# A change to a kernel

A Trainium2 kernel in raw Bass. Each change is traced through the code before it is run; then its result is given, and at the end why.

## The inputs

From the reference program:

~~~python
kernel_name = 'mk_gnn_resnorm_d4_gnn_r32_e7ddc2'
~~~

The reference program's inputs, by name, type and shape:

~~~text
x: float32 [3125, 96]
src: int32 [50000]
dst: int32 [50000]
edge_attr_32: float32 [50000, 32]
edge_weight: float32 [50000]
L1_gnn_W0: float32 [2, 96, 96]
L1_gnn_b0: float32 [2, 96]
L1_gnn_W1: float32 [2, 96, 96]
L1_gnn_b1: float32 [2, 96]
L1_gnn_W2: float32 [2, 192, 96]
L1_gnn_b2: float32 [2, 96]
L3_gnn_W1_msg: float32 [96, 96]
L3_gnn_W1_edge: float32 [32, 96]
L3_gnn_W1_root: float32 [96, 96]
L3_gnn_b1: float32 [96]
L3_gnn_W2_msg: float32 [96, 96]
L3_gnn_W2_edge: float32 [32, 96]
L3_gnn_W2_root: float32 [96, 96]
L3_gnn_b2: float32 [96]
~~~

## The kernel

This version passes the check below. Parts that the changes do not touch are left out, as marked.

~~~python
from contextlib import ExitStack, contextmanager
import concourse.bass as bass
from concourse import mybir
F32 = mybir.dt.float32
F16 = mybir.dt.float16
BF16 = mybir.dt.bfloat16
I32 = mybir.dt.int32
ALU = mybir.AluOpType
ACT = mybir.ActivationFunctionType
AX = mybir.AxisListType
RMAX = bass.bass_isa.ReduceOp.max
P = 128
N, D, E, DE = 3125, 96, 50000, 32
NB = -(-N // P)
NP = NB * P
TURN = 28
# ... lines 17 to 19 left out
NW = -(-N // (2 * W)) * 2
MORE = -(-T // 8) * 8
CHAINS = 2
STEP = MORE // CHAINS
# ... lines 24 to 28 left out
LANES = 4
# ... lines 30 to 33 left out
GROUP = 4
GROUPS = [(a, min(GROUP, NB - a)) for a in range(0, NB, GROUP)]
NG = len(GROUPS)
ENDS = 5
NEND = NB // ENDS
ROOTS_SAGE = 1 + NEND
# ... lines 40 to 51 left out
BY_ACT = (1, 4, 7, 10, 13, 16, 19, 22)
LIMBS = 4
# ... lines 54 to 57 left out
BY_DVE = tuple(b for b in range(NB) if b not in BY_ACT)
SPLIT_B = 13
EPS = 1e-5
# ... lines 61 to 64 left out
    def sem(name):
        used.append(nc.alloc_semaphore(f"{name}_{tag}"))
        return used[-1]
# ... lines 68 to 75 left out
        self.eng, self.sem, self.n = eng, sem, 0
# ... lines 77 to 80 left out
def carver(at):
    flat, at_byte = at.rearrange("p i n -> p (i n)"), [0]
    def take(name, shape, dtype):
# ... lines 84 to 90 left out
        part = flat[0:shape[0], start:start + count * size // 2]
        part = part if dtype == F16 else part.bitcast(dtype)
# ... lines 93 to 96 left out
def blocks_of(ap):
    return ap.rearrange("p (i f) -> p i f", f=D)
def bc_last(ap, n):
    return ap.unsqueeze(2).to_broadcast([ap.shape[0], ap.shape[1], n])
def square_root(nc, act, m, n, x, blk=slice(0, NB)):
    act.wait_ge(m.var_ready, n)
    nc.scalar.activation(m.sd[:, blk], x[:, blk], ACT.Sqrt).then_inc(m.root_done, 1)
def inverse_root(nc, v, do, m, n, x, blk=slice(0, NB)):
    v.wait_ge(m.root_done, n)
    do(nc.vector.reciprocal(m.sd[:, blk], m.sd[:, blk]))
    do(nc.vector.tensor_tensor(m.nt[:, blk], m.sd[:, blk], m.sd[:, blk], ALU.mult))
    do(nc.vector.tensor_tensor(m.nt[:, blk], m.nt[:, blk], x[:, blk], ALU.mult))
    do(nc.vector.tensor_scalar(m.nt[:, blk], m.nt[:, blk], -0.5, 1.5, ALU.mult, ALU.add))
    do(nc.vector.tensor_tensor(x[:, blk], m.sd[:, blk], m.nt[:, blk], ALU.mult))
def centre(nc, do, m, t, sq, blk):
    do(nc.vector.tensor_reduce(m.st1[:, blk], t[:, blk, :], AX.X, ALU.add))
    do(nc.vector.tensor_scalar(m.st1[:, blk], m.st1[:, blk], 1.0 / D, None, ALU.mult))
# ... lines 114 to 123 stand in the diff
    do(nc.vector.tensor_copy(m.kf[:], k[:, 0:1]))
    do(nc.vector.tensor_scalar(m.kf[:], m.kf[:], 40.0, None, ALU.max))
    do(nc.vector.tensor_scalar(m.kg[:], m.kf[:], -1.0, 254.0 + 13.0, ALU.mult, ALU.add))
    do(nc.vector.tensor_copy(k[:, 0:1], m.kg[:]))
    do(nc.vector.tensor_scalar(scale.bitcast(I32), k[:, 0:1], 23, None, ALU.logical_shift_left))
    do(nc.vector.tensor_scalar(m.kg[:], m.kf[:], 13.0, None, ALU.subtract))
    do(nc.vector.tensor_copy(k[:, 0:1], m.kg[:]))
    do(nc.vector.tensor_scalar(unscale.bitcast(I32), k[:, 0:1], 23, None, ALU.logical_shift_left))
def prepare(nc, m, d):
    with stage(nc, "prepare") as (c, sem):
        sb = carver(m.at[:])
# ... lines 135 to 177 left out
        offr, keys, turned = sem("offsets_read"), sem("slot_keys"), sem("keys_turned")
# ... lines 179 to 207 left out
        def _(v):
# ... lines 209 to 234 left out
            for k in range(TN):
                if k >= 2:
                    v.wait_ge(free, k - 1)
                for out, part, n in ((onehi, hi16, HIGH), (onelo, lo16, LOW)):
                    lanes = part[:, k * TURN:(k + 1) * TURN].rearrange("p (g j) -> p g j", j=LANES)
                    shape = [P, TURN // LANES, n, LANES]
# ... lines 241 to 247 left out
            nc.vector.tensor_scalar(m.dinv[:], m.deg[:], 1.0, None, ALU.add).then_inc(m.var_ready, 1)
            inverse_root(nc, v, do, m, 1, m.dinv[:])
            v.sem_inc(degs, 1)
# ... lines 251 to 339 left out
            v.wait_ge(turned, 1)
# ... lines 341 to 343 left out
        def _(a):
            a.wait_ge(iotas, 3)
            nc.scalar.activation(m.row4[:], bc_last(rowi[:, 0:KEYS], LANES), ACT.Copy).then_inc(spread4, 1)
            square_root(nc, a, m, 1, m.dinv[:])
        @b.tensor
        def _(pe):
# ... lines 350 to 375 left out
            mm.then_inc(turned, 1)
def build_counts(nc, m, d):
    with stage(nc, "build") as (c, sem):
        sb = lambda n, s, t: c.enter_context(nc.sbuf_tensor(n, s, t))
        CH, RING, LEAD, PAIRS = 2 * LANES, 3, 2, 8
        FIXED, CHUNKS = NW // CH, SLOTS // CH
# ... lines 382 to 386 left out
        cleared, largest = sem("spare_columns_cleared"), sem("largest_attribute")
        onehot, product = sem("onehot_chunks"), sem("slot_products")
        copied, added = sem("pairs_copied"), [sem("first_chain_added"), sem("second_chain_added")]
# ... lines 390 to 392 left out
        def _(g):
            nc.gpsimd.memset(m.at[:, :, NW * W:NP], 0.0).then_inc(cleared, 1)
            nc.gpsimd.partition_all_reduce(m.eall_max[:], m.emax[:], P, RMAX).then_inc(largest, 1)
            g.wait_ge(largest, 1)
# ... lines 397 to 404 left out
        def _(a):
            for n in range(SLOTS // 2):
                a.wait_ge(product, 2 * n + 2)
                pair = m.ps[:, n % 8, :].rearrange("p (a k) -> p a k", a=2)[:, :, 0:KEYS]
                if n < NW // 2:
                    nc.scalar.activation(m.at[:, :, 2 * W * n:2 * W * (n + 1)].rearrange("p i (a w) -> p i a w", w=W),
                                         pair.rearrange("p a (i w) -> p i a w", w=W), ACT.Copy).then_inc(copied, 1)
# ... lines 412 to 418 left out
        def _(v):
            nc.vector.memset(blank[:], 0.0).then_inc(emptied, 1)
            def lanes_of(table, q):
                if q < FIXED:
                    return table[:, CH * q:CH * (q + 1)].rearrange("p (h j) -> p h j", h=2)
                at = LANES * (q - FIXED)
                return table[:, NW:SLOTS].rearrange("p (h j) -> p h j", h=CHAINS)[:, :, at:at + LANES]
            def onehots(q):
                if q >= RING:
                    v.wait_ge(product, CH * (q - RING + 1))
                for out, table, n in ((onekey, m.keyT, KEYS), (oneplace, m.lowT, P)):
                    lanes = lanes_of(table, q).unsqueeze(2).to_broadcast([P, 2, n, LANES])
                    iota = m.row4[:, 0:n, :].unsqueeze(1).to_broadcast([P, 2, n, LANES])
                    made = nc.vector.tensor_tensor(out[:, q % RING], lanes, iota, ALU.is_equal)
                made.then_inc(onehot, 1)
# ... lines 434 to 439 left out
            for j in range(STEP):
                if j % LANES == 0 and FIXED + LEAD + j // LANES < CHUNKS:
                    onehots(FIXED + LEAD + j // LANES)
                if j % CH == 0:
                    n = min(CH, STEP - j)
                    for x in range(CHAINS):
                        at = NW + x * STEP + j
# ... lines 447 to 473 left out
def count_product(nc, m, parts, blk, bank, before=None):
# ... lines 475 to 480 left out
def appnp(nc, m, d):
    with stage(nc, "l0") as (c, sem):
        sb = lambda n, s, t: c.enter_context(nc.sbuf_tensor(n, s, t))
        parts = m.parts
# ... lines 485 to 488 left out
        gm, ga = sb("gm", [P, 1], F32), sb("ga", [P, 1], F32)
        back = sb("back", [P, NB], F32)
        un, scl = sb("un0", [P, 1], F32), sb("scl0", [P, 1], F32)
        chain, mx, amx, ready = sem("l0_chain"), sem("g_max"), sem("g_max_all"), sem("g_parts")
        prod, taken, high = sem("l0_products"), sem("l0_product_taken"), sem("high_part")
        tmp1 = sem("l0_partial")
        deep, normed, highs = sb("squares", [P, ENDS, D], F32), sem("x_normed"), sem("x_high_parts")
# ... lines 496 to 548 left out
        def _(v):
# ... lines 550 to 587 left out
            def split_row(k, r):
# ... lines 589 to 591 left out
                nc.vector.tensor_tensor(parts[:, nxt, i, D:2 * D], t2[:, r % 2, :], parts[:, nxt, i, 0:D],
                                        ALU.subtract).then_inc(ready, 1)
            def norm_start(g):
                blk = slice(g * ENDS, (g + 1) * ENDS)
                centre(nc, do, m, g0, deep[:], blk)
                nc.vector.tensor_scalar(m.st2[:, blk], m.st2[:, blk], 1.0 / D, EPS, ALU.mult,
                                        ALU.add).then_inc(m.var_ready, 1)
# ... lines 599 to 603 left out
            def low_part(g):
                blk = slice(g * ENDS, (g + 1) * ENDS)
                v.wait_ge(normed, g + 1)
                v.wait_ge(highs, g + 1)
# ... lines 608 to 632 left out
        def _(pe):
            pe.sem_inc(taken, NBK)
            with pe.Fori(0, STEPS // 2) as k:
                for r in range(2 * NB):
                    pe.wait_ge(taken, 2 * NB * k + (r + 1))
                    before = (lambda s: pe.wait_ge(ready, 2 * NB * k + (r + s + 1))) if r % NB == 0 else None
                    count_product(nc, m, parts[:, r // NB], r % NB, r % NBK, before).then_inc(prod, 1)
def sage(nc, m, d):
    with stage(nc, "l1") as (c, sem):
        sb = lambda n, s, t: c.enter_context(nc.sbuf_tensor(n, s, t))
# ... lines 643 to 648 left out
        bias = m.w[:, 0:4 * D].rearrange("p (l s f) -> p l s f", l=2, s=2)
# ... lines 650 to 652 left out
        xT, aggT = sb("sage_xT", [D, 2, GROUP * P], F32), spare("aggT", [D, 2, P], F32)
        gmx, gm, ga = sb("gmx1", [P, NEND], F32), sb("gm1", [P, 1], F32), sb("ga1", [P, 1], F32)
        un, scl = sb("un1", [P, 1], F32), sb("scl1", [P, 1], F32)
        wl, chain, wready = sem("sage_weights"), sem("sage_chain"), sem("weights_ready")
        wturned, wtc, wprod, spread = sem("w_turned"), sem("wT_copied"), sem("w_products"), sem("b_spread")
        turned, xcp = sem("x_turned"), sem("xT_copied")
# ... lines 659 to 661 left out
        mx, amx, scales = sem("y_max"), sem("y_max_all"), sem("scale_known")
        highs, ready = sem("y_high_parts"), sem("y_parts")
# ... lines 664 to 667 left out
        def _(sp):
            for l in range(2):
                sp.dma_start(w[:, l, 0, :], d.W1[l]).then_inc(wl, 16)
                sp.dma_start(w[:, l, 1, :], d.W0[l]).then_inc(wl, 16)
                sp.dma_start(w[:, l, 2, :], d.W2[l, 0:D, :]).then_inc(wl, 16)
                sp.dma_start(w[:, l, 3, :], d.W2[l, D:2 * D, :]).then_inc(wl, 16)
                sp.dma_start(b01[:, l, 0:1], d.b1[l].rearrange("(f a) -> f a", a=1), allow_slow_non_contiguous=True).then_inc(wl, 16)
                sp.dma_start(b01[:, l, 1:2], d.b0[l].rearrange("(f a) -> f a", a=1), allow_slow_non_contiguous=True).then_inc(wl, 16)
                sp.dma_start(b2[:, l, :], d.b2[l:l + 1, :].to_broadcast([P, D])).then_inc(wl, 16)
            sp.wait_ge(wl, 14 * 16)
        @b.gpsimd
        def _(g):
            g.wait_ge(mx, 1)
            nc.gpsimd.partition_all_reduce(ga[:], gm[:], P, RMAX).then_inc(amx, 1)
        @b.scalar
        def _(a):
            for layer in range(2):
                back = 1.0 / XSCALE if layer == 0 else un[:]
                roots = ROOTS_SAGE + layer * NEND
                for i in range(NB + 4):
                    n = layer * NB + i
                    if i < NB and i % GROUP == 0:
                        h = layer * NG + i // GROUP
                        cols = GROUPS[i // GROUP][1] * P
                        a.wait_ge(turned, h + 1)
                        if h >= 2:
                            a.wait_ge(outd, layer * NB + i - GROUP if i >= 2 * GROUP else NB * layer - (GROUP - i) // GROUP)
                        nc.scalar.activation(xT[:, h % 2, 0:cols], m.ps[0:D, 3, 0:cols], ACT.Copy).then_inc(xcp, 1)
                    if i < NB:
# ... lines 697 to 699 left out
                        nc.scalar.activation(agg[:, n % 2, :], m.ps[:, n % 3, 0:D], ACT.Copy, scale=back).then_inc(half, 1)
                    if n == 0:
                        a.wait_ge(wturned, 1)
                        nc.scalar.activation(wT[:], m.ps[0:D, 6, 0:4 * D],
                                             ACT.Copy).then_inc(wtc, 1)
                    if 1 <= i <= NB:
# ... lines 706 to 708 left out
                        nc.scalar.activation(aggT[:, (n - 1) % 2, :], m.ps[0:D, 4 + (n - 1) % 2, 0:P],
                                             ACT.Copy).then_inc(aggtc, 1)
# ... lines 711 to 716 left out
                if layer == 0:
                    a.wait_ge(scales, 1)
                    for g in range(NEND):
                        nc.scalar.activation(m.parts[:, 0, ends(g), 0:D], y[:, ends(g), :], ACT.Copy,
                                             scale=scl[:]).then_inc(highs, 1)
        @b.vector
        def _(v):
            do = Chain(v, chain)
            def spread_biases():
                v.wait_ge(wl, 14 * 16)
# ... lines 727 to 730 left out
            def fold_weights():
# ... lines 732 to 738 left out
                v.sem_inc(wready, 1)
            def deviation(g):
# ... lines 741 to 746 left out
                nc.vector.scalar_tensor_tensor(m.st2[:, blk], m.st2[:, blk], 1.0 / (D - 1), m.padcol[:, blk], ALU.mult,
                                               ALU.add).then_inc(m.var_ready, 1)
            spread_biases()
            for layer in range(2):
                back = 1.0 / XSCALE if layer == 0 else un[:]
                roots = ROOTS_SAGE + layer * NEND
                for i in range(NB + 4):
# ... lines 754 to 760 left out
                    if 3 <= i <= NB + 2 and last_of(i - 3):
# ... lines 762 to 765 left out
                        if layer == 0:
                            v.sem_inc(normed, 1)
                            do(nc.vector.tensor_reduce(gmx[:, g:g + 1], y[:, blk, :].rearrange("p i f -> p (i f)"), AX.X,
                                                       ALU.max, apply_absolute_value=True))
                        else:
                            do(nc.vector.tensor_tensor(y[:, blk, :], y[:, blk, :], m.x[:, blk, :], ALU.add))
                            centre(nc, do, m, y, deep[:], blk)
                            nc.vector.tensor_scalar(m.st2[:, blk], m.st2[:, blk], 1.0 / D, EPS, ALU.mult,
                                                    ALU.add).then_inc(m.var_ready, 1)
# ... lines 775 to 779 left out
                    if 2 <= i <= NB + 1:
# ... lines 781 to 783 left out
                        nc.vector.scalar_tensor_tensor(term[:, q % 2, :], bias[:, layer, 1, :], m.deg[:, i - 2:i - 1],
                                                       bias[:, layer, 0, :], ALU.mult, ALU.add).then_inc(biased, 1)
# ... lines 786 to 792 left out
                if layer == 0:
                    nc.vector.tensor_reduce(gm[:], gmx[:], AX.X, ALU.max).then_inc(mx, 1)
                    v.wait_ge(amx, 1)
                    scale_of(nc, do, m, ga[:], scl[:], un[:])
                    v.sem_inc(scales, 1)
                    for g in range(NEND):
                        v.wait_ge(highs, g + 1)
                        nc.vector.scalar_tensor_tensor(m.parts[:, 0, ends(g), D:2 * D], y[:, ends(g), :], scl[:],
                                                       m.parts[:, 0, ends(g), 0:D], ALU.mult,
                                                       ALU.subtract).then_inc(ready, 1)
        @b.tensor
        def _(pe):
            for layer in range(2):
                src = m.x if layer == 0 else y
                for i in range(NB + 2):
                    n = layer * NB + i
                    if i < NB:
                        if i % GROUP == 0:
# ... lines 811 to 813 left out
                            if h >= 1:
                                pe.wait_ge(xcp, h)
                            for j in range(count):
                                tr = nc.tensor.transpose(m.ps[0:D, 3, j * P:(j + 1) * P], src[:, i + j, :], m.ident[:])
                            tr.then_inc(turned, 1)
# ... lines 819 to 823 left out
                        count_product(nc, m, m.parts[:, 0], i, n % 3, parts_made).then_inc(prod, 1)
                    if n == 0:
                        pe.wait_ge(wl, 14 * 16)
                        for l in range(2):
                            for s in range(2):
                                at = (2 * l + s) * D
                                tr = nc.tensor.transpose(m.ps[0:D, 6, at:at + D], w[:, l, s, :], m.ident[0:D, 0:D])
                        tr.then_inc(wturned, 1)
                    if n == 1:
                        pe.wait_ge(wtc, 1)
                        pe.wait_ge(spread, 4)
                        for l in range(2):
                            for s in range(2):
                                at = (2 * l + s) * D
# ... lines 838 to 850 left out
                    if i >= 2:
                        q, h = n - 2, layer * NG + (i - 2) // GROUP
                        off = (i - 2) % GROUP * P
                        pe.wait_ge(xcp, h + 1)
# ... lines 855 to 861 left out
def weighted_sum(nc, m, d):
    with stage(nc, "l2") as (c, sem):
        sb = lambda n, s, t: c.enter_context(nc.sbuf_tensor(n, s, t))
# ... lines 865 to 870 left out
        sums = sb("sums", [P, NB, D], F32)
# ... lines 872 to 876 left out
        eld, wl = sem("edges_loaded3"), sem("conv_weights")
        srcti, srctf = sb("srcti", [P, T], I32), sb("srctf", [P, T], F32)
        srct = sb("srct", [P, T], F16)
        stl, stm, sts = sem("sources_turned_loaded"), sem("sources_centred"), sem("sources_stored")
        rep, rowd = sem("carry_column"), sem("carry_row")
        chain, xst = sem("l2_chain"), sem("x_stored")
        fetched = [sem(f"weights_loaded_{r}") for r in range(R)]
# ... lines 884 to 889 stand in the diff
            rows = d.mt.rearrange("(k p a) -> p k a", p=P, a=NP)
            sp.dma_start(d.xt.rearrange("(i p) f -> p i f", p=P), m.x[:]).then_inc(xst, 16)
# ... lines 892 to 904 left out
        def _(g):
            g.wait_ge(xst, 16)
# ... lines 907 to 912 stand in the diff
            do = Chain(v, chain)
            v.wait_ge(eld, 16)
# ... lines 915 to 921 left out
            do(nc.vector.tensor_scalar(mcol[:], mcol[:], 1.0, BIG, ALU.subtract, ALU.mult))
            nc.vector.tensor_scalar(mrep[:], m.ones[:, 0:D], mcol[:], None, ALU.mult).then_inc(rep, 1)
            do(nc.vector.tensor_tensor(e_end[:], m.rowptr[:], m.deg[:], ALU.add))
            do(nc.vector.tensor_scalar(e_end[:], e_end[:], 1.0, 0.0, ALU.subtract, ALU.max))
            do(nc.vector.tensor_copy(m.endi[:], e_end[:]))
            def stream_of(out, x):
# ... lines 928 to 933 left out
                do(nc.vector.tensor_tensor(out[:], out[:], rem[:], ALU.subtract))
# ... lines 935 to 940 left out
            do(nc.vector.tensor_scalar(m.some[:], m.deg[:], 0.0, None, ALU.is_gt))
            v.wait_ge(stl, 16)
            do(nc.vector.tensor_copy(srctf[:], srcti[:]))
            nc.vector.tensor_scalar(srct[:], srctf[:], -float(MID), None, ALU.add).then_inc(stm, 1)
# ... lines 945 to 950 stand in the diff
            for a, n in CUTS[1::2]:
                nc.vector.tensor_copy(wide[:, a:a + n], m.ps[0:D, a // CW, 0:n]).then_inc(wided_v, 1)
            for g in range(NB // ENDS):
                blk = slice(g * ENDS, (g + 1) * ENDS)
                v.wait_ge(back, g + 1)
# ... lines 956 to 962 stand in the diff
            for k in range(2):
                a.dma_start(m.wmr[:, k, 0:D], d.Wmsg[k]).then_inc(wl, 16)
                a.dma_start(m.wmr[:, k, D:2 * D], d.Wroot[k]).then_inc(wl, 16)
                for l in range(LIMBS):
                    a.dma_start(m.we[l * DE:(l + 1) * DE, k, :], d.Wedge[k]).then_inc(wl, 16)
                a.dma_start(m.bias[:, k, :], d.bias[k].rearrange("(a f) -> a f", a=1).to_broadcast([P, D])).then_inc(wl, 16)
            a.wait_ge(whole, 1)
# ... lines 970 to 976 stand in the diff
                pe.wait_ge(fetched[k % R], 16 * (k // R) + 16)
                if k == NB:
# ... lines 979 to 987 left out
            pe.sem_inc(whole, 1)
# ... lines 989 to 997 left out
                tr.then_inc(back, 1)
class TableSems:
# ... lines 1000 to 1005 stand in the diff
            a, n = GROUPS[g]
            if ready:
                ready(a + n - 1)
            if g >= 2:
                pe.wait_ge(q.xcp, base + g - 1)
            for j in range(n):
                tr = nc.tensor.transpose(m.ps[0:D, 5 + g % 2, j * P:(j + 1) * P], x[:, a + j, :], m.ident[:])
            tr.then_inc(q.turned, 1)
        if g >= 1:
            p, (a, n) = g - 1, GROUPS[g - 1]
# ... lines 1016 to 1054 stand in the diff
        hotv, hota, gapd = sem("onehots_by_vector"), sem("onehots_by_scalar"), sem("gaps")
        used, closed, picked = sem("onehots_used"), sem("picked_terms_added"), sem("rows_picked")
        paired, seeded = sem("pairs_added"), sem("first_maximum_set")
# ... lines 1058 to 1061 left out
        cgd, res, ost = sem("carries_selected"), sem("result"), sem("out_stored")
# ... lines 1063 to 1065 left out
        by_vector, by_scalar = len(BY_DVE), len(BY_ACT)
        @b.sync
        def _(sp):
# ... lines 1069 to 1071 left out
                sp.dma_start(ea[:, k % 2, :, :], limbs[:, k * TURN:(k + 1) * TURN, :]).then_inc(eal[k % 2], 16)
            def store_run(k, h):
                a, n = STORES[h]
# ... lines 1075 to 1082 stand in the diff
                if k + 2 < TN:
                    sp.wait_ge(terms, NEG * k + NEG)
                    load_ea(k + 2)
                sp.wait_ge(ran, TURN * k + TURN)
                store_run(k, 1)
            for r in rst[0] + rst[1]:
# ... lines 1089 to 1101 stand in the diff
                    for j in range(a, a + n):
                        if j > PICKS or k >= 1:
# ... lines 1104 to 1110 left out
                        nc.gpsimd.indirect_dma_start(msg[:, k % 2, j, :], None, d.yt,
# ... lines 1112 to 1121 left out
        def _(a_):
            sources = d.srct.rearrange("(t e) -> t e", e=P)
            def load_sources(k):
                of = sources[k * TURN:k * TURN + PICKS, :]
                a_.dma_start(srcb[:, k % 2, :, :], of.unsqueeze(0).to_broadcast([P, PICKS, P])).then_inc(srcl[k % 2], 16)
            def onehots(k, blocks):
                for b in blocks:
                    n = BY_ACT.index(b)
                    a_.wait_ge(srcl[k % 2], 16 * (k // 2) + 16)
                    if k >= 1:
                        a_.wait_ge(used, NB * (k - 1) + b + 1)
                    nc.scalar.activation(gap[:], srcb[:, k % 2, :, :].rearrange("p i e -> p (i e)"), ACT.Abs,
                                         bias=m.unshift[:, b:b + 1]).then_inc(gapd, 1)
                    a_.wait_ge(gapd, by_scalar * k + n + 1)
                    nc.scalar.activation(hot[:, b, :], gap[:], ACT.Relu, bias=1.0, scale=-1.0).then_inc(hota, 1)
                    a_.wait_ge(hota, by_scalar * k + n + 1)
            def take_rows(k):
                for i in range(PBANKS):
                    a_.wait_ge(closed, PBANKS * k + i + 1)
                    if k >= 1:
                        a_.wait_ge(paired, PBANKS * (k - 1) + i + 1)
                    nc.scalar.activation(pairs[:, 2 * i:2 * i + 2, :, :].rearrange("p i a f -> p (i a f)"),
                                         m.ps[:, i, 0:4 * D], ACT.Copy).then_inc(picked, 1)
            low = [b for b in BY_ACT if b < SPLIT_B]
            high = [b for b in BY_ACT if b >= SPLIT_B]
# ... lines 1147 to 1156 stand in the diff
            take_rows(0)
            for k in range(TN):
                if k + 1 < TN:
                    onehots(k + 1, high)
                if k + 2 < TN:
                    if k + 3 < TN:
                        a_.wait_ge(hotv, by_vector * (k + 2))
                        load_sources(k + 3)
                    onehots(k + 2, low)
                if k + 1 < TN:
# ... lines 1167 to 1175 stand in the diff
            def onehots(k, blocks):
                for b in blocks:
                    v.wait_ge(srcl[k % 2], 16 * (k // 2) + 16)
                    if k >= 1:
                        v.wait_ge(used, NB * (k - 1) + b + 1)
                    nc.vector.tensor_scalar(hot[:, b, :], srcb[:, k % 2, :, :].rearrange("p i e -> p (i e)"),
# ... lines 1182 to 1210 stand in the diff
            v.wait_ge(seeded, 1)
            def add_pairs(k, i):
# ... lines 1213 to 1215 left out
            def add_terms(k, e):
# ... lines 1217 to 1219 left out
                nc.vector.tensor_tensor(msg[:, k % 2, a:a + n, :], msg[:, k % 2, a:a + n, :],
                                        blocks_of(m.ps[:, PBANKS + e % EBANKS, 0:n * D]),
                                        ALU.add).then_inc(added, 1)
            for k in range(TN):
                made = [(k + 1, b) for b in high if k + 1 < TN], [(k + 2, b) for b in low if k + 2 < TN]
                made = [x for part in made for x in part]
# ... lines 1226 to 1251 left out
            for g, (a, n) in enumerate(GROUPS):
                v.wait_ge(rd, g + 1)
                nc.vector.tensor_tensor(root[:, a:a + n, :], blocks_of(m.ps[:, 2 + g % 2, 0:n * D]),
                                        bc_mid(m.bias[:, layer, :], n), ALU.add).then_inc(rc, 1)
# ... lines 1256 to 1260 left out
            for g in range(NB // ENDS):
                blk = slice(g * ENDS, (g + 1) * ENDS)
                v.wait_ge(cgd, g + 1)
                do(nc.vector.tensor_tensor(cg[:, blk, :], blocks_of(m.ps[:, g, 0:ENDS * D]),
                                           bc_last(m.nocarry[:, blk], D), ALU.add))
            v.wait_ge(rc, NG)
            copied = 0
            for g in range(NB // ENDS):
                blk = slice(g * ENDS, (g + 1) * ENDS)
                v.wait_ge(rgd[g], 16 * ENDS)
                do(nc.vector.tensor_tensor(rg[:, blk, :], rg[:, blk, :], cg[:, blk, :], ALU.max))
                do(nc.vector.tensor_tensor(rg[:, blk, :], rg[:, blk, :], bc_last(some[:, blk], D), ALU.mult))
                do(nc.vector.tensor_tensor(rg[:, blk, :], rg[:, blk, :], root[:, blk, :], ALU.add))
                do(nc.vector.scalar_tensor_tensor(m.y[:, blk, :], rg[:, blk, :], 0.01, rg[:, blk, :], ALU.mult,
                                                  ALU.max))
# ... lines 1276 to 1298 stand in the diff
                else:
                    pe.wait_ge(hotv, by_vector * k + (BY_DVE.index(b) + 1))
                for i in range(PICKS):
                    if b == 0 and not first and i % 2 == 0:
                        pe.wait_ge(picked, PBANKS * k + (i // 2 + 1 - PBANKS))
                    at = 2 * D * (i % 2)
                    mm = nc.tensor.matmul(m.ps[:, i // 2, at:at + 2 * D], hot[:, b, i * P:(i + 1) * P], parts[:, b, :],
                                          start=(b == 0 and i % 2 == 0), stop=False, skip_group_check=True)
                mm.then_inc(used, 1)
            def close(k, odd, half):
                pe.wait_ge(eal[odd], 16 * half + 16)
                for i in range(PICKS):
                    at = 2 * D * (i % 2)
                    mm = nc.tensor.matmul(m.ps[:, i // 2, at:at + D], ea[:, odd, i, :], wl[:], start=False,
# ... lines 1313 to 1315 left out
            def edge_terms(k, odd, half, first, e):
# ... lines 1317 to 1322 left out
                for j in range(n):
                    mm = nc.tensor.matmul(m.ps[:, PBANKS + e % EBANKS, j * D:(j + 1) * D], ea[:, odd, a + j, :], wl[:],
                                          start=True, stop=True)
                mm.then_inc(terms, 1)
            def turn(k, odd, half, first, more):
                done = 0
                for e in range(NEG):
                    edge_terms(k, odd, half, first, e)
                    if more:
                        upto = -(-(e + 1) * NB // NEG)
                        for b in range(done, upto):
                            pick(k + 1, 1 - odd, half + odd, False, b)
# ... lines 1335 to 1341 stand in the diff
            close(0, 0, 0)
            turn(0, 0, 0, True, True)
# ... lines 1344 to 1351 left out
            for g, (a, n) in enumerate(GROUPS):
                if g >= 2:
                    pe.wait_ge(rc, g - 1)
                for j in range(n):
                    mm = nc.tensor.matmul(m.ps[:, 2 + g % 2, j * D:(j + 1) * D], m.xT[:, (a + j) * P:(a + j + 1) * P],
                                          m.wmr[:, layer, D:2 * D], start=True, stop=True)
# ... lines 1358 to 1361 left out
            if layer == 0:
# ... lines 1363 to 1370 left out
                pe.wait_ge(seld, NG)
            pe.wait_ge(rc, NG)
# ... lines 1373 to 1382 left out
def program(nc, x, src_s, dst_s, w_s, src_rows, dst_rows, eaT, src_t, W0, b0, W1, b1, W2, b2,
# ... lines 1384 to 1389 left out
    d.Wmsg, d.Wedge, d.Wroot, d.bias = [Wm1, Wm2], [We1, We2], [Wr1, Wr2], [c1, c2]
    d.off = dram("off", [SG * P], I32)
    d.mt = dram("weight_matrix", [MB * P * NP], F32)
    d.xt, d.yt = dram("x_table", [NP, D], F32), dram("y_table", [NP, D], F32)
    d.eas = dram("edge_limbs", [LIMBS, DE, T, P], F16)
    d.run, d.srct = dram("run_max", [EP, D], F32), dram("sources_by_tile", [EP], F16)
    with ExitStack() as c:
        sb = lambda n, s, t: c.enter_context(nc.sbuf_tensor(n, s, t))
        m = Names()
        m.ps = c.enter_context(nc.psum_tensor("ps", [P, 8, 512], F32))
        m.x = sb("x_sb", [P, NB, D], F32)
        m.row, m.row16, m.col = sb("row", [P, P], F32), sb("row16", [P, 256], F16), sb("col", [P, 1], F32)
# ... lines 1402 to 1406 left out
        m.var_ready, m.root_done = c.enter_context(nc.semaphore("variances")), c.enter_context(nc.semaphore("roots"))
        m.st1, m.st2 = sb("st1", [P, NB], F32), sb("st2", [P, NB], F32)
        m.ki, m.kf, m.kg = sb("ki", [P, 1], I32), sb("kf", [P, 1], F32), sb("kg", [P, 1], F32)
        m.emax, m.eall_max = sb("emax", [P, 1], F32), sb("emax_all", [P, 1], F32)
        m.es, m.unes = sb("ea_scale", [P, 1], F32), sb("ea_unscale", [P, 1], F32)
        m.before, m.carried = sb("before", [P, PARTS], F32), sb("carried", [P, PARTS], I32)
        with ExitStack() as with_at:
            m.at = with_at.enter_context(nc.sbuf_tensor("at", [P, NB, NP], F16))
# ... lines 1415 to 1423 left out
            m.parts = with_at.enter_context(nc.sbuf_tensor("parts", [P, 2, NB, 2 * D], F16))
# ... lines 1425 to 1433 left out
        m.xT, m.ytab = sb("xT_sb", [D, NP], F32), sb("ytab", [P, NB, D], F32)
        m.wmr, m.we = sb("w_msg_root", [D, 2, 2 * D], F32), sb("w_edge", [LIMBS * DE, 2, D], F32)
        m.bias = sb("conv_bias", [P, 2, D], F32)
# ... lines 1437 to 1443 stand in the diff
def kernel(x, src, dst, edge_attr_32, edge_weight, L1_gnn_W0, L1_gnn_b0, L1_gnn_W1, L1_gnn_b1, L1_gnn_W2,
           L1_gnn_b2, L3_gnn_W1_msg, L3_gnn_W1_edge, L3_gnn_W1_root, L3_gnn_b1, L3_gnn_W2_msg,
# ... lines 1446 to 1449 left out
    def padded(a, rows, value=0):
        a = np.asarray(a)
        out = np.full((rows,) + a.shape[1:], value, a.dtype)
        out[:a.shape[0]] = a
        return out
    s, t = padded(src, EP + P, NP - 1), padded(dst, EP + P, NP - 1)
    ea = padded(edge_attr_32, EP).reshape(P, T, DE)
# ... lines 1457 to 1476 left out
~~~

## The check

Each version is built for the chip and then run in the instruction-level simulator with its race detector on. The run must end, and the outputs must be finite and agree with the reference within bounds. A version can fail by a data race, a semaphore race, a deadlock, NaN or inf, wrong values, a read of memory that it has not written, or a refusal by the build. The simulator fills memory that was never written with NaN and refuses most reads of bytes that still belong to an earlier tile.

## Change 1, to the kernel above

~~~diff
--- before.py
+++ after.py
@@ -114,10 +114,12 @@
     do(nc.vector.tensor_tensor(t[:, blk, :], t[:, blk, :], bc_last(m.st1[:, blk], D), ALU.subtract))
     do(nc.vector.tensor_tensor(sq, t[:, blk, :], t[:, blk, :], ALU.mult))
     do(nc.vector.tensor_reduce(m.st2[:, blk], sq, AX.X, ALU.add))
-def scale_by_deviation(nc, v, do, m, out, t, n):
-    nc.vector.tensor_scalar(m.st2[:], m.st2[:], 1.0 / D, EPS, ALU.mult, ALU.add).then_inc(m.var_ready, 1)
-    inverse_root(nc, v, do, m, n, m.st2[:])
-    do(nc.vector.tensor_tensor(out[:], t[:], bc_last(m.st2[:], D), ALU.mult))
+def variance(nc, m, blk):
+    nc.vector.tensor_scalar(m.st2[:, blk], m.st2[:, blk], 1.0 / D, EPS, ALU.mult, ALU.add).then_inc(m.var_ready, 1)
+def normalise(nc, v, do, m, out, t, g, roots):
+    blk = slice(g * ENDS, (g + 1) * ENDS)
+    inverse_root(nc, v, do, m, roots + g + 1, m.st2[:], blk)
+    do(nc.vector.tensor_tensor(out[:, blk, :], t[:, blk, :], bc_last(m.st2[:, blk], D), ALU.mult))
 def scale_of(nc, do, m, big, scale, unscale):
     k = m.ki
     do(nc.vector.tensor_scalar(k[:, 0:1], big.bitcast(I32), 23, None, ALU.logical_shift_right))
@@ -884,6 +886,8 @@
         used, farg = sem("weights_used"), sem("carried_x_gathered")
         whole, wided, wided_v = sem("sums_done"), sem("sums_copied"), sem("sums_copied_v")
         back = sem("sums_turned_back")
+        bound, bounds = sb("bound", [P, 8], F32), sb("bounds", [P, 8], F32)
+        big, widest, widests = sb("largest", [P, 4], F32), sem("weight_maxima"), sem("weight_maxima_all")
         b = c.enter_context(nc.Block())
         @b.sync
         def _(sp):
@@ -907,6 +911,8 @@
             for q in range(PARTS):
                 nc.gpsimd.indirect_dma_start(far[:, q, :], None, d.xt,
                                              bass.IndirectOffsetOnAxis(m.carried[:, q:q + 1], 0)).then_inc(farg, 16)
+            g.wait_ge(widest, 1)
+            nc.gpsimd.partition_all_reduce(bounds[:], bound[:], P, RMAX).then_inc(widests, 1)
             g.wait_ge(farg, 16 * PARTS)
         @b.vector
         def _(v):
@@ -945,6 +951,27 @@
             do(nc.vector.tensor_scalar(m.shift[:], m.row[:, 0:NB], float(P), m.col[:], ALU.mult, ALU.add))
             do(nc.vector.tensor_scalar(m.shift[:], m.shift[:], -float(MID), None, ALU.add))
             do(nc.vector.tensor_scalar(m.unshift[:], m.shift[:], -1.0, None, ALU.mult))
+            v.wait_ge(wl, 144 + 32 * (LIMBS - 1))
+            do(nc.vector.memset(bound[:], 0.0))
+            for at, part in ((0, m.wmr[:, 0, 0:D]), (1, m.wmr[:, 0, D:2 * D]), (2, m.wmr[:, 1, 0:D]), (3, m.we[:, 0, :]),
+                             (4, m.we[:, 1, :]), (5, m.bias[:, 0, :])):
+                do(nc.vector.tensor_reduce(bound[0:part.shape[0], at:at + 1], part, AX.X, ALU.max,
+                                           apply_absolute_value=True))
+            v.sem_inc(widest, 1)
+            v.wait_ge(widests, 1)
+            col = lambda i: bounds[:, i:i + 1]
+            y0, y1, c1, edge = (big[:, i:i + 1] for i in range(4))
+            do(nc.vector.tensor_scalar(y0, col(0), 1.04 * D, None, ALU.mult))
+            do(nc.vector.tensor_scalar(c1, col(1), 1.04 * D, None, ALU.mult))
+            do(nc.vector.tensor_tensor(c1, c1, y0, ALU.add))
+            do(nc.vector.tensor_tensor(c1, c1, col(5), ALU.add))
+            do(nc.vector.tensor_scalar(edge, col(3), m.eall_max[:], 1.04 * DE, ALU.mult, ALU.mult))
+            do(nc.vector.tensor_tensor(c1, c1, edge, ALU.add))
+            do(nc.vector.tensor_scalar(y1, c1, col(2), 1.04 * D, ALU.mult, ALU.mult))
+            for k, y in enumerate((y0, y1)):
+                do(nc.vector.tensor_scalar(edge, col(3 + k), m.unes[:], None, ALU.mult))
+                do(nc.vector.tensor_tensor(y, y, edge, ALU.max))
+                scale_of(nc, do, m, y, m.scl[:, k:k + 1], m.un[:, k:k + 1])
             v.wait_ge(rowd, 1)
             do(nc.vector.tensor_copy(m.mrow[:], m.ps[0:D, 7, 0:P]))
             v.wait_ge(whole, 1)
@@ -956,7 +983,10 @@
                 do(nc.vector.tensor_tensor(sums[:, blk, :], blocks_of(m.ps[:, (g + 7) % 8, 0:ENDS * D]), m.x[:, blk, :],
                                            ALU.add))
                 centre(nc, do, m, sums, sq[:, blk, :], blk)
-            scale_by_deviation(nc, v, do, m, m.x, sums, ROOTS_SAGE + 3 * NEND + 1)
+                variance(nc, m, blk)
+                if g >= 1:
+                    normalise(nc, v, do, m, m.x, sums, g - 1, ROOTS_SAGE + 3 * NEND)
+            normalise(nc, v, do, m, m.x, sums, NEND - 1, ROOTS_SAGE + 3 * NEND)
         @b.scalar
         def _(a):
             a.dma_start(m.srci[:], d.src_s).then_inc(wl, 16)
@@ -970,7 +1000,8 @@
             for q, n in CUTS[0::2]:
                 nc.scalar.activation(wide[:, q:q + n], m.ps[0:D, q // CW, 0:n], ACT.Copy).then_inc(wided, 1)
             a.wait_ge(wl, 144 + 32 * (LIMBS - 1))
-            square_root(nc, a, m, ROOTS_SAGE + 3 * NEND + 1, m.st2[:])
+            for g in range(NEND):
+                square_root(nc, a, m, ROOTS_SAGE + 3 * NEND + g + 1, m.st2[:], slice(g * ENDS, (g + 1) * ENDS))
         @b.tensor
         def _(pe):
             for k in range(MB):
@@ -1000,6 +1031,7 @@
     def __init__(self, sem):
         self.turned, self.xcp = sem("x_turned"), sem("xT_copied")
         self.yd, self.yc = sem("y_product"), sem("y_copied")
+        self.high, self.low = sem("y_high_parts"), sem("y_low_parts")
 def table_products(nc, pe, m, q, x, w, base, ready=None):
     for g in range(NG + 1):
         if g < NG:
@@ -1016,39 +1048,47 @@
             pe.wait_ge(q.xcp, base + p + 1)
             if p >= 2:
                 pe.wait_ge(q.yc, base + p - 1)
+                pe.wait_ge(q.high, base + p - 1)
             for j in range(n):
                 mm = nc.tensor.matmul(m.ps[:, p % 2, j * D:(j + 1) * D], m.xT[:, (a + j) * P:(a + j + 1) * P], w,
                                       start=True, stop=True)
             mm.then_inc(q.yd, 1)
-def table_turned(nc, a_, m, q, base):
-    for g, (a, n) in enumerate(GROUPS):
-        a_.wait_ge(q.turned, base + g + 1)
-        nc.scalar.activation(m.xT[:, a * P:(a + n) * P], m.ps[0:D, 5 + g % 2, 0:n * P], ACT.Copy).then_inc(q.xcp, 1)
-def table_copy(nc, v, m, q, base, g):
+def table_turned(nc, a_, m, q, base, scl):
+    for g in range(NG + 1):
+        if g < NG:
+            a, n = GROUPS[g]
+            a_.wait_ge(q.turned, base + g + 1)
+            nc.scalar.activation(m.xT[:, a * P:(a + n) * P], m.ps[0:D, 5 + g % 2, 0:n * P], ACT.Copy).then_inc(q.xcp, 1)
+        if g >= 1:
+            a, n = GROUPS[g - 1]
+            a_.wait_ge(q.yd, base + g)
+            nc.scalar.activation(m.yparts[:, a:a + n, 0:D], blocks_of(m.ps[:, (g - 1) % 2, 0:n * D]), ACT.Copy,
+                                 scale=scl).then_inc(q.high, 1)
+def table_copy(nc, v, m, q, base, g, scl):
     a, n = GROUPS[g]
     v.wait_ge(q.yd, base + g + 1)
-    nc.vector.tensor_reduce(m.ymax[:, g:g + 1], m.ps[:, g % 2, 0:n * D], AX.X, ALU.max, apply_absolute_value=True)
-    nc.vector.tensor_copy(m.ytab[:, a:a + n, :], blocks_of(m.ps[:, g % 2, 0:n * D])).then_inc(q.yc, 1)
+    nc.vector.tensor_scalar(m.ytab[:, a:a + n, :], blocks_of(m.ps[:, g % 2, 0:n * D]), scl, None,
+                            ALU.mult).then_inc(q.yc, 1)
+    v.wait_ge(q.yc, base + g + 1)
+    v.wait_ge(q.high, base + g + 1)
+    nc.vector.tensor_tensor(m.yparts[:, a:a + n, D:2 * D], m.ytab[:, a:a + n, :], m.yparts[:, a:a + n, 0:D],
+                            ALU.subtract).then_inc(q.low, 1)
 def edge_conv(nc, m, d, layer, out):
     with stage(nc, f"conv_{layer}") as (c, sem):
         sb = lambda n, s, t: c.enter_context(nc.sbuf_tensor(n + f"_c{layer}", s, t))
-        root = sb("scaled_y_then_root", [P, NB, D], F32)
-        scaledy = root
+        root = sb("root", [P, NB, D], F32)
+        parts, scl, un = m.yparts, m.scl[:, layer:layer + 1], m.un[:, layer:layer + 1]
         ea = sb("ea", [LIMBS * DE, 2, TURN, P], F16)
         wl, wrest = sb("w_limbs", [LIMBS * DE, D], F16), sb("w_rest", [LIMBS * DE, D], F32)
         msg, pairs = sb("messages", [P, 2, TURN, D], F32), sb("picked_pairs", [P, PICKS, 2, D], F32)
         carT, carr, lastT = sb("carT", [D, P], F32), sb("carr", [P, D], F32), sb("lastT", [D, P], F32)
-        parts = sb("yparts", [P, NB, 2 * D], F16)
         hot = sb("source_onehots", [P, NB, PK], F16)
         after = carver(hot[:])
         rg, cg, qrep = after("rg", [P, NB, D], F32), after("cg", [P, NB, D], F32), after("stream_rep", [P, NB, P], F32)
         srcb, gap = sb("sources_spread", [P, 2, PICKS, P], F16), sb("source_gaps", [P, PK], F16)
-        gm, ga, wm = sb("gmc", [P, 1], F32), sb("gac", [P, 1], F32), sb("wmax", [LIMBS * DE, 1], F32)
-        un, scl = sb("unc", [P, 1], F32), sb("sclc", [P, 1], F32)
         some = sb("some_unscaled", [P, NB], F32)
         q, chain, ydone = TableSems(sem), sem("conv_chain"), sem("ends_done")
-        mx, amx, scales, scaled = sem("y_max"), sem("y_max_all"), sem("scale_known"), sem("y_scaled")
-        highs, split, wscaled = sem("y_high_parts"), sem("y_parts"), sem("edge_weights_scaled")
+        wscaled = sem("edge_weights_scaled")
         yst, eal = sem("y_stored"), [sem("ea_a"), sem("ea_b")]
         got = [[sem(f"rows_{side}_{g}_gathered") for g in range(NEG)] for side in "ab"]
         srcl = [sem("sources_a_loaded"), sem("sources_b_loaded")]
@@ -1075,8 +1115,9 @@
                 sp.dma_start(rdram[:, k * TURN + a:k * TURN + a + n, :], msg[:, k % 2, a:a + n, :]).then_inc(rst[k % 2][h], 16)
             load_ea(0)
             load_ea(1)
-            sp.wait_ge(scaled, 1)
-            sp.dma_start(d.yt.rearrange("(i p) f -> p i f", p=P), scaledy[:]).then_inc(yst, 16)
+            if layer == 0:
+                sp.wait_ge(q.yc, NG)
+            sp.dma_start(d.yt.rearrange("(i p) f -> p i f", p=P), m.ytab[:]).then_inc(yst, 16)
             for k in range(TN):
                 sp.wait_ge(ran, TURN * k + STORES[1][0] + 1)
                 store_run(k, 0)
@@ -1089,13 +1130,13 @@
                 sp.wait_ge(r, 16 * (TN // 2))
             sp.wait_ge(yst, 16)
             if layer == 1:
-                sp.wait_ge(res, 1)
-                sp.dma_start(out.rearrange("(i p) f -> p i f", p=P), m.x[:]).then_inc(ost, 16)
-                sp.wait_ge(ost, 16)
+                for g in range(NEND):
+                    blk = slice(g * ENDS, (g + 1) * ENDS)
+                    sp.wait_ge(res, g + 1)
+                    sp.dma_start(out.rearrange("(i p) f -> p i f", p=P)[:, blk, :], m.x[:, blk, :]).then_inc(ost, 16)
+                sp.wait_ge(ost, 16 * NEND)
         @b.gpsimd
         def _(g):
-            g.wait_ge(mx, 1)
-            nc.gpsimd.partition_all_reduce(ga[:], gm[:], P, RMAX).then_inc(amx, 1)
             g.wait_ge(yst, 16)
             for k in range(TN):
                 for e, (a, n) in enumerate(EGROUPS):
@@ -1147,10 +1188,8 @@
             load_sources(0)
             load_sources(1)
             if layer == 0:
-                table_turned(nc, a_, m, q, 0)
+                table_turned(nc, a_, m, q, 0, scl)
             onehots(0, BY_ACT)
-            a_.wait_ge(scales, 1)
-            nc.scalar.activation(parts[:, :, 0:D], m.ytab[:], ACT.Copy, scale=scl[:]).then_inc(highs, 1)
             a_.wait_ge(hotv, by_vector)
             load_sources(2)
             onehots(1, low)
@@ -1167,9 +1206,10 @@
                     take_rows(k + 1)
             if layer == 0:
                 nc.scalar.activation(qrep[:], bc_last(m.last_stream[:], P), ACT.Copy).then_inc(spread, 1)
-                table_turned(nc, a_, m, q, NG)
+                table_turned(nc, a_, m, q, NG, m.scl[:, 1:2])
             if layer == 1:
-                square_root(nc, a_, m, ROOTS_SAGE + 3 * NEND + 2, m.st2[:])
+                for g in range(NEND):
+                    square_root(nc, a_, m, ROOTS_SAGE + 4 * NEND + g + 1, m.st2[:], slice(g * ENDS, (g + 1) * ENDS))
         @b.vector
         def _(v):
             do = Chain(v, chain)
@@ -1182,29 +1222,16 @@
                                             m.shift[:, b:b + 1], None, ALU.is_equal).then_inc(hotv, 1)
             if layer == 0:
                 for g in range(NG):
-                    table_copy(nc, v, m, q, 0, g)
-                v.wait_ge(q.yc, NG)
-            do(nc.vector.tensor_reduce(gm[:], m.ymax[:], AX.X, ALU.max))
-            do(nc.vector.tensor_reduce(wm[:], m.we[:, layer, :], AX.X, ALU.max, apply_absolute_value=True))
-            do(nc.vector.tensor_scalar(wm[:], wm[:], m.unes[:], None, ALU.mult))
-            nc.vector.tensor_tensor(gm[:], gm[:], wm[:], ALU.max).then_inc(mx, 1)
+                    table_copy(nc, v, m, q, 0, g, scl)
             nc.vector.memset(msg[:, 1, TURN - 1, :], -BIG).then_inc(seeded, 1)
-            onehots(0, BY_DVE[:by_vector // 2])
-            v.wait_ge(amx, 1)
-            scale_of(nc, do, m, ga[:], scl[:], un[:])
-            v.sem_inc(scales, 1)
-            nc.vector.tensor_scalar(scaledy[:], m.ytab[:], scl[:], None, ALU.mult).then_inc(scaled, 1)
-            v.wait_ge(scaled, 1)
-            v.wait_ge(highs, 1)
-            nc.vector.tensor_tensor(parts[:, :, D:2 * D], scaledy[:], parts[:, :, 0:D], ALU.subtract).then_inc(split, 1)
-            onehots(0, BY_DVE[by_vector // 2:])
-            do(nc.vector.tensor_scalar(wrest[:], m.we[:, layer, :], scl[:], m.unes[:], ALU.mult, ALU.mult))
+            onehots(0, BY_DVE)
+            do(nc.vector.tensor_scalar(wrest[:], m.we[:, layer, :], scl, m.unes[:], ALU.mult, ALU.mult))
             do(nc.vector.tensor_copy(wl[:], wrest[:]))
             do(nc.vector.tensor_tensor(wrest[:], wrest[:], wl[:], ALU.subtract))
             for l in LOWROWS:
                 do(nc.vector.tensor_copy(wl[l * DE:(l + 1) * DE, :], wrest[l * DE:(l + 1) * DE, :]))
             v.sem_inc(wscaled, 1)
-            do(nc.vector.tensor_scalar(some[:], m.some[:], un[:], None, ALU.mult))
+            do(nc.vector.tensor_scalar(some[:], m.some[:], un, None, ALU.mult))
             low = [b for b in BY_DVE if b < SPLIT_B]
             high = [b for b in BY_DVE if b >= SPLIT_B]
             onehots(1, low)
@@ -1276,23 +1303,27 @@
                 if layer == 0:
                     v.sem_inc(ydone, 1)
                     while sum(GROUPS[copied]) <= g * ENDS:
-                        table_copy(nc, v, m, q, NG, copied)
+                        table_copy(nc, v, m, q, NG, copied, m.scl[:, 1:2])
                         copied += 1
                 if layer == 1:
                     do(nc.vector.tensor_tensor(m.y[:, blk, :], m.y[:, blk, :], m.x[:, blk, :], ALU.add))
                     centre(nc, do, m, m.y, rg[:, blk, :], blk)
+                    variance(nc, m, blk)
+                    if g >= 1:
+                        normalise(nc, v, do, m, m.x, m.y, g - 1, ROOTS_SAGE + 4 * NEND)
+                        v.sem_inc(res, 1)
             if layer == 0:
                 for g in range(copied, NG):
-                    table_copy(nc, v, m, q, NG, g)
-                v.wait_ge(q.yc, 2 * NG)
+                    table_copy(nc, v, m, q, NG, g, m.scl[:, 1:2])
             if layer == 1:
-                scale_by_deviation(nc, v, do, m, m.x, m.y, ROOTS_SAGE + 3 * NEND + 2)
+                normalise(nc, v, do, m, m.x, m.y, NEND - 1, ROOTS_SAGE + 4 * NEND)
                 v.sem_inc(res, 1)
         @b.tensor
         def _(pe):
             if layer == 0:
                 table_products(nc, pe, m, q, m.x, m.wmr[:, 0, 0:D], 0)
                 pe.wait_ge(q.yc, NG)
+                pe.wait_ge(q.low, NG)
             def pick(k, odd, half, first, b):
                 if b in BY_ACT:
                     pe.wait_ge(hota, by_scalar * k + (BY_ACT.index(b) + 1))
@@ -1335,7 +1366,6 @@
                         done = upto
                 if more:
                     close(k + 1, 1 - odd, half + odd)
-            pe.wait_ge(split, 1)
             for b in range(NB):
                 pick(0, 0, 0, True, b)
             pe.wait_ge(wscaled, 1)
@@ -1437,7 +1467,8 @@
         m.last_stream = sb("last_stream", [P, NB], F32)
         m.nocarry, m.some = sb("nocarry", [P, NB], F32), sb("some", [P, NB], F32)
         m.shift, m.unshift = sb("shift", [P, NB], F32), sb("unshift", [P, NB], F32)
-        m.ymax = sb("ymax", [P, NG], F32)
+        m.yparts = sb("yparts", [P, NB, 2 * D], F16)
+        m.scl, m.un = sb("scales", [P, 2], F32), sb("unscales", [P, 2], F32)
         weighted_sum(nc, m, d)
         edge_conv(nc, m, d, 0, out)
         edge_conv(nc, m, d, 1, out)
~~~

### Trace

1. Hunks in order.
- 114: `scale_by_deviation` becomes `variance` and `normalise` per block of ENDS; `m.st2`, `m.sd`, `m.nt`, `var_ready`, `root_done`.
- 884: new `bound`, `bounds`, `big`; semaphores `widest`, `widests`.
- 907: GpSimd all-reduce of `bound` into `bounds`.
- 945: VectorE reduces `m.wmr`, `m.we`, `m.bias` into `bound`, forms `m.scl`, `m.un`.
- 956, 970: per-block variance, root and normalise in `weighted_sum`.
- 1000: semaphores `q.high`, `q.low`.
- 1016: `table_products` waits on `q.high`; `table_turned` now reads PSUM banks 0/1 into `m.yparts[.., 0:D]`; `table_copy` writes scaled `m.ytab` and `m.yparts[.., D:2D]`; `scaledy`, local `parts`, `gm`, `ga`, `wm` and six semaphores go.
- 1075: `d.yt` is stored from `m.ytab` after `q.yc >= NG`.
- 1089: output store in NEND pieces; GpSimd reduce removed.
- 1147, 1167: ScalarE calls take `scl`; five roots in layer 1.
- 1182: dynamic scale block removed from VectorE.
- 1276: `table_copy` with `m.scl[:, 1:2]`; per-block normalise; `v.wait_ge(q.yc, 2 * NG)` removed; `pe.wait_ge(q.low, NG)` added.
- 1335: `pe.wait_ge(split, 1)` removed.
- 1437: `m.yparts`, `m.scl`, `m.un` become program-level; `m.ymax` goes.

2. Constants. NB = 25, NG = 7 (GROUPS (0,4) … (24,1)), NEND = 5, ROOTS_SAGE = 6.

3. Do the root counts agree with the passing code? The old wait in `weighted_sum` was 6 + 15 + 1 = 22 after one increment, so `var_ready` and `root_done` stand at 21 on entry. New: `variance` for g = 0..4 lifts `var_ready` to 22..26; ScalarE waits 21 + g + 1 = 22..26; `normalise(g)` waits `root_done >= roots + g + 1` = 22..26. In conv 1 the base is 6 + 4·5 = 26, and the waits are 27..31 on both sides. The counts meet.

4. Order inside the normalise loop. At g = 0: centre, `variance(0)`. At g = 1: centre, `variance(1)`, `normalise(0)` waits root 22, which needs only `var_ready >= 22`, already issued. The unchained `variance(0)` write of `st2[:, 0:5]` reaches VectorE's later read through `var_ready`, ScalarE, `root_done`. ScalarE's write of `sd[:, 5:10]` runs beside VectorE's work on `sd[:, 0:5]`: disjoint SBUF columns. `normalise(0)` writes `m.x[:, 0:5]`, last read by VectorE in the chained add of g = 0. `res` is raised at g = 1..4 and once after the loop, five in all, against SP waits 1..5, and `ost` ends at 80 = 16·NEND. The body of `Chain` is left out, so whether `do` waits for completion before `v.sem_inc(res, 1)` is not shown.

5. The bound block. `wl` receives 16 for `m.srci` plus, per k, 16·(2 + 4 + 1) = 112, total 16 + 224 = 240; the wait is 144 + 32·3 = 240, the full count, so all weights have landed. ScalarE issues these DMAs before `a.wait_ge(whole, 1)`, so the new VectorE wait does not close a cycle with `whole`. `memset(bound, 0.0)` covers columns 6, 7 and partitions 96..127 of columns 0..2, which the reduces on the 96-partition `m.wmr` leave alone. GpSimd waits `widest >= 1`, VectorE waits `widests >= 1` before `col(i)`. All operands are SBUF, so GpSimd may touch them. `y0`, `c1`, `edge`, `y1` are each written before read; pointer scalars `m.eall_max`, `col(2)`, `m.unes` are all F32. `m.scl` and `m.un` are written here, a stage before their first read. The lines that order `unes` are left out.

6. Values. The factor 1.04·D = 99.8 bounds |x·W| when the sum of |x| over a normalised row is at most D, which holds since the squares sum to at most D. The scale is a power of two from `scale_of`, and a looser bound only costs low bits in the fp16 parts, most for `y1`. How large that loss is depends on the weights and cannot be formed from the printed lines.

7. PSUM banks 0/1 in the passing version. PE writes `m.ps[:, p % 2, j*D:(j+1)*D]` and raises `q.yd`. The only readers were two VectorE instructions in `table_copy`, one engine. ScalarE read only banks 5/6.

8. The same banks after the change, layer 0, base 0. Group 0: PE's last matmul takes `q.yd` to 1. ScalarE in `table_turned` at g = 1 runs `a_.wait_ge(q.yd, base + g)` = 1, then reads `blocks_of(m.ps[:, (g - 1) % 2, 0:n * D])`, bank 0, columns 0:384, all 128 partitions. VectorE in `table_copy` at g = 0 runs `v.wait_ge(q.yd, base + g + 1)` = 1, then reads `blocks_of(m.ps[:, g % 2, 0:n * D])`, bank 0, columns 0:384. Middle trip, group 3: both wait `q.yd >= 4`, both read bank 1. Last, group 6: both wait 7, both read bank 0, columns 0:96.

9. Does anything order these two reads? VectorE's `v.wait_ge(q.high, base + g + 1)` stands after its PSUM read, guarding the subtract. ScalarE never waits on `q.yc` inside `table_turned`; its waits are `q.turned` and `q.yd`. PE's waits on `q.yc` and `q.high` at `base + p - 1` only hold back the overwrite of the bank two groups later (p = 2 waits for 1 and 1, correct). One increment therefore releases both readers onto the same bank and quadrants. The Trainium skill, in "PSUM — Partial Sum Buffer", states that two engines on one bank and quadrant at once collide, a ScalarE read against a VectorE read included, that the hardware does not arbitrate, and that colliding readers mostly get wrong data. This is an unordered bank conflict on each of the seven groups, and again with base NG = 7.

10. Remaining waits, layer 0. The subtract reads `m.ytab` after `q.yc` and the high part after `q.high`. SP stores `d.yt` after `q.yc >= 7`. PE's `q.low >= 7` replaces `split` and implies all seven `q.high` increments, so `pick` writes banks 0.. after both readers finished.

11. End of layer 0. ScalarE rewrites `m.yparts[.., 0:D]` after `q.yd >= 8`, which follows all picks in PE order; the same page states that matmuls complete in program order. VectorE rewrites `m.ytab` after `rgd` waits; the link back to `yst` passes through GpSimd's `g.wait_ge(yst, 16)`. With `v.wait_ge(q.yc, 2 * NG)` gone, `table_copy` still waits `q.yc >= 14`, but nothing printed waits for `q.low >= 14`; layer 1 relies on the exit of `stage`, whose lines are left out. `root` no longer aliases the stored table, which removes a hazard.

12. Space. `yparts` (25·192·2 = 9600 bytes a partition) moves to program level and so also lives through `weighted_sum`, whose tile list is partly left out; the total cannot be formed.

13. Weighing. Counts, initial writes and operands close. A build refusal for space is not shown by the printed lines. The first fault met is at the start of `edge_conv` layer 0: ScalarE and VectorE read PSUM bank 0 on the same `q.yd >= 1` with no edge between them, on every schedule. It precedes any loss of precision from step 6. The forecast is a PSUM bank conflict, with some room for a pass if the detector lets read against read through.

Verdict before the run: it fails with a data race (chance of passing: 27 in 100).

### Result

The version failed with a data race.

~~~text
PsumBankConflict: PSUM bank conflict (core 0): Activation READ(ps) and the earlier DVE READ(ps) both use PSUM bank 0, partitions 0-31, and nothing orders them: the earlier instruction is DVE instruction #2965 and engine Activation is only synchronized with DVE instructions through #2964.
Prior Instruction I-17495 : DVE TensorScalarPtr wait:S[y_product_conv_0]>=1 out=[dt.float32@ytab_set:[[2400, 128], [1, 384]]] in=[dt.float32@ps_set:[[4096, 128], [1, 384]], dt.float32@scales_set:[[2, 128], [1, 1]]] op0=AluOpType.mult reverse0=False op1=AluOpType.bypass reverse1=False apply_transpose=False is_tensor_scalar_addr=False is_scalar_tensor_tensor=False is_tensor_tensor_scan=False negate_second_output=False  update:S[y_copied_conv_0]++1
Current Instruction I-16547 : ACT Activation wait:S[y_product_conv_0]>=1 out=[dt.float16@yparts_set:[[4800, 128], [192, 4], [1, 96]]] in=[dt.float32@ps_set:[[4096, 128], [1, 384]], 0, dt.float32@scales_set:[[2, 128], [1, 1]], 0] func=ActivationFunctionType.Copy  update:S[y_high_parts_conv_0]++1
~~~

## Trying a fix

Steps 8 and 9 found it: Activation I-16547 and DVE I-17495 both read bank 0 on `y_product_conv_0` >= 1. ScalarE must wait on `q.yc`, for both bases; VectorE already waits on `q.high` afterwards. Step 11's unfinished `q.low` tail gets a closing wait.

~~~diff
--- before.py
+++ after.py
@@ -1062,5 +1062,5 @@
         if g >= 1:
             a, n = GROUPS[g - 1]
-            a_.wait_ge(q.yd, base + g)
+            a_.wait_ge(q.yc, base + g)
             nc.scalar.activation(m.yparts[:, a:a + n, 0:D], blocks_of(m.ps[:, (g - 1) % 2, 0:n * D]), ACT.Copy,
                                  scale=scl).then_inc(q.high, 1)
@@ -1316,4 +1316,5 @@
                 for g in range(copied, NG):
                     table_copy(nc, v, m, q, NG, g, m.scl[:, 1:2])
+                v.wait_ge(q.low, 2 * NG)
             if layer == 1:
                 normalise(nc, v, do, m, m.x, m.y, NEND - 1, ROOTS_SAGE + 4 * NEND)
~~~

Now each group runs from PE's product to VectorE's read, then ScalarE's read, then the subtract; `q.yc` follows `q.yd`, so the product is covered. VectorE raises `q.yc` before it waits on `q.high`, so no cycle forms, and `q.low` reaches 14. In the second use, blocks needed by the next transpose are finished before each `table_copy`. Space has passed the build; the looser scale bound and left-out lines remain risks, smaller than the cure is sure. Chance of passing: 81 in 100.

The patched version passed the check.

The pass confirms the order VectorE's read, ScalarE's read, subtract; the patched version was not run on a chip. It cures the conflict: the two reads of a group can no longer overlap. ScalarE's later copies in `table_turned` now also stand behind VectorE's read. "ScalarE must wait on `q.yc`" is too strong: VectorE could wait on `q.high` before its read. Whether the closing `q.low` wait is needed rests on the left-out exit of `stage`. PE's `pe.wait_ge(q.yc, base + p - 1)` is now implied by `q.high`.

## Why change 1 failed

The Trainium skill, "PSUM — Partial Sum Buffer", gives the rule: two engines on one bank and quadrant at once collide, read against read included. On a chip the results would be harmed where the reads overlap: the page reports an error status and mostly wrong data. Before the change VectorE alone read the table products, while `table_turned` read banks 5/6 only, so `q.yd` was enough.

The trace in hindsight. The forecast was right, by the real cause: steps 8 and 9 decided it. Step 7 holds for the table products only: in `take_rows` ScalarE already read bank 0, through `m.ps[:, i, 0:4 * D]`, in another phase. The result settles step 13's doubt, since the detector refuses read against read, and step 12's, since the build found space. The wait for `q.low >= 14` that step 11 found missing is present in the patched version. The patched version's pass shows step 6's loss within bounds for these inputs. Steps 4, 5, 11 and 12 rested partly on left-out lines and said so.

To carry over. When a change adds a read or write of a PSUM bank and quadrant that another engine also reads or writes, list the waits in front of both. The same wait on the producer's semaphore orders two readers after the matmul but not against each other, and accesses by two engines to one bank and quadrant at once collide, two reads included.
